# Tail of a fused ViT token, attention and MoE kernel: front pieces moved to another PSUM bank, filler matmuls, earlier expert products and scatters, and a split last expert tile

A Trainium2 kernel in raw Bass, reviewed for correctness before it was run.

## The reference

~~~python
import numpy as np
import jax
import jax.numpy as jnp
def _softmax(x, axis=-1):
    return jax.nn.softmax(x, axis=axis)
def _gelu(x):
    return jax.nn.gelu(x, approximate=True)
def _silu(x):
    return jax.nn.silu(x)
def _sigmoid(x):
    return jax.nn.sigmoid(x)
def _layernorm(x, axis=-1, eps=1e-05):
    m = jnp.mean(x, axis=axis, keepdims=True)
    v = jnp.var(x, axis=axis, keepdims=True)
    return (x - m) / jnp.sqrt(v + eps)
def _scatter_add(tgt, idx, src, axis=0):
    return tgt.at[idx].add(src)
def _segment_sum(src, seg, n):
    return jax.ops.segment_sum(src, seg, n)
kernel_name = 'mk_vit_tower_d1_tok_img512_r4_ed41d7'
def setup_inputs(seed: int=0):
    np.random.seed(seed)
    _w = jnp.asarray
    def _rec_inputs():
        import jax
        import jax.numpy as jnp
        _rk = jax.random.key(seed)
        x = -0.000190493 + 0.999948 * jax.random.normal(jax.random.fold_in(_rk, 1), (64, 2, 104, 104), jnp.float32)
        return x
    x = _rec_inputs()
    def _L0_tok_setup():
        import jax, jax.numpy as jnp
        import numpy as np
        HP = 4
        PATCH = 8
        EPS = 1e-07
        def _shifts(x):
            h, w = (x.shape[2], x.shape[3])
            pad2 = ((0, 0), (0, 0))
            left_up = jnp.pad(x[:, :, HP:, :w - HP], pad2 + ((0, HP), (HP, 0)))
            right_up = jnp.pad(x[:, :, HP:, HP:], pad2 + ((0, HP), (0, HP)))
            left_down = jnp.pad(x[:, :, :h - HP, :w - HP], pad2 + ((HP, 0), (HP, 0)))
            right_down = jnp.pad(x[:, :, :h - HP, HP:], pad2 + ((HP, 0), (0, HP)))
            return (left_up, right_up, left_down, right_down)
        key = jax.random.key(seed)
        k1, k2, k3, k4 = jax.random.split(key, 4)
        B, C, S = (128, 2, 104)
        embed_dim = 128
        x = jax.random.normal(k1, (B, C, S, S), dtype=jnp.float32)
        gamma = 1.0 + 0.05 * jax.random.normal(k2, (10, S, S), dtype=jnp.float32)
        beta = 0.05 * jax.random.normal(k3, (10, S, S), dtype=jnp.float32)
        W = 0.02 * jax.random.normal(k4, (embed_dim, 10, PATCH, PATCH), dtype=jnp.float32)
        b = jnp.zeros((embed_dim,), dtype=jnp.float32)
        return {'x': x, 'gamma': gamma, 'beta': beta, 'W': W, 'b': b}
    _L0_tok_all = _L0_tok_setup()
    _L0_tok_in = {k: v for k, v in _L0_tok_all.items() if k in ('gamma', 'beta', 'W', 'b')}
    del _L0_tok_all
    def _L0_attn_setup():
        import jax, jax.numpy as jnp
        import numpy as np
        HEADS = 8
        DIM_HEAD = 64
        NB_FEATURES = 64
        DIM = 128
        key = jax.random.key(seed)
        ks = jax.random.split(key, 4)
        b, n = (2, 2048)
        x = jax.random.normal(ks[0], (b, n, DIM), jnp.float32)
        Wqkv = jax.random.normal(ks[1], (3 * HEADS * DIM_HEAD, DIM), jnp.float32) / np.sqrt(DIM).astype(np.float32)
        Wout = jax.random.normal(ks[2], (DIM, HEADS * DIM_HEAD), jnp.float32) / np.sqrt(HEADS * DIM_HEAD).astype(np.float32)
        bout = jnp.zeros((DIM,), jnp.float32)
        proj = jax.random.normal(ks[3], (NB_FEATURES, DIM_HEAD), jnp.float32) / np.sqrt(DIM_HEAD).astype(np.float32)
        return {'x': x, 'Wqkv': Wqkv, 'Wout': Wout, 'bout': bout, 'proj': proj}
    _L0_attn_all = _L0_attn_setup()
    _L0_attn_in = {k: v for k, v in _L0_attn_all.items() if k in ('Wqkv', 'Wout', 'bout', 'proj')}
    del _L0_attn_all
    def _L0_ffn_setup():
        import jax, jax.numpy as jnp
        import numpy as np
        B, S, D, F, E, K = (4, 512, 128, 512, 8, 2)
        key = jax.random.key(seed)
        kx, kg, kw, kv, k2 = jax.random.split(key, 5)
        scale = 0.02
        return {'x': jax.random.normal(kx, (B, S, D), dtype=jnp.float32), 'Wg': jax.random.normal(kg, (D, E), dtype=jnp.float32) * scale, 'W': jax.random.normal(kw, (E, D, F), dtype=jnp.float32) * scale, 'V': jax.random.normal(kv, (E, D, F), dtype=jnp.float32) * scale, 'W2': jax.random.normal(k2, (E, F, D), dtype=jnp.float32) * scale}
    _L0_ffn_all = _L0_ffn_setup()
    _L0_ffn_in = {k: v for k, v in _L0_ffn_all.items() if k in ('Wg', 'W', 'V', 'W2')}
    del _L0_ffn_all
    return {'x': x, 'L0_tok_gamma': _L0_tok_in['gamma'], 'L0_tok_beta': _L0_tok_in['beta'], 'L0_tok_W': _L0_tok_in['W'], 'L0_tok_b': _L0_tok_in['b'], 'L0_attn_Wqkv': _L0_attn_in['Wqkv'], 'L0_attn_Wout': _L0_attn_in['Wout'], 'L0_attn_bout': _L0_attn_in['bout'], 'L0_attn_proj': _L0_attn_in['proj'], 'L0_ffn_Wg': _L0_ffn_in['Wg'], 'L0_ffn_W': _L0_ffn_in['W'], 'L0_ffn_V': _L0_ffn_in['V'], 'L0_ffn_W2': _L0_ffn_in['W2']}
def reference(x, L0_tok_gamma, L0_tok_beta, L0_tok_W, L0_tok_b, L0_attn_Wqkv, L0_attn_Wout, L0_attn_bout, L0_attn_proj, L0_ffn_Wg, L0_ffn_W, L0_ffn_V, L0_ffn_W2):
    import jax
    import jax.numpy as jnp
    def _L0_tok_ref(x, gamma, beta, W, b):
        import jax, jax.numpy as jnp
        import numpy as np
        HP = 4
        PATCH = 8
        EPS = 1e-07
        def _shifts(x):
            h, w = (x.shape[2], x.shape[3])
            pad2 = ((0, 0), (0, 0))
            left_up = jnp.pad(x[:, :, HP:, :w - HP], pad2 + ((0, HP), (HP, 0)))
            right_up = jnp.pad(x[:, :, HP:, HP:], pad2 + ((0, HP), (0, HP)))
            left_down = jnp.pad(x[:, :, :h - HP, :w - HP], pad2 + ((HP, 0), (HP, 0)))
            right_down = jnp.pad(x[:, :, :h - HP, HP:], pad2 + ((HP, 0), (0, HP)))
            return (left_up, right_up, left_down, right_down)
        lu, ru, ld, rd = _shifts(x)
        concat = jnp.concatenate((x, lu, ru, ld, rd), axis=1)
        mean = jnp.mean(concat, axis=(1, 2, 3), keepdims=True)
        var = jnp.var(concat, axis=(1, 2, 3), keepdims=True)
        normed = (concat - mean) * jax.lax.rsqrt(var + EPS)
        normed = normed * gamma[None] + beta[None]
        y = jax.lax.conv_general_dilated(normed, W, window_strides=(PATCH, PATCH), padding='VALID', dimension_numbers=('NCHW', 'OIHW', 'NCHW'))
        y = y + b[None, :, None, None]
        B, E = (y.shape[0], y.shape[1])
        y = y.reshape(B, E, -1).transpose(0, 2, 1)
        return y
    def _L0_attn_ref(x, Wqkv, Wout, bout, proj):
        import jax, jax.numpy as jnp
        import numpy as np
        HEADS = 8
        DIM_HEAD = 64
        NB_FEATURES = 64
        DIM = 128
        b, n, _ = x.shape
        scale = DIM_HEAD ** (-0.5)
        qkv = jnp.einsum('bnd,ed->bne', x, Wqkv)
        q, k, v = jnp.split(qkv, 3, axis=-1)
        to_heads = lambda t: t.reshape(b, n, HEADS, DIM_HEAD).transpose(0, 2, 1, 3)
        q = to_heads(q) * scale
        k = to_heads(k)
        v = to_heads(v)
        q_prime = jnp.exp(jnp.einsum('bhnd,fd->bhnf', q, proj))
        k_prime = jnp.exp(jnp.einsum('bhnd,fd->bhnf', k, proj))
        k_sum = k_prime.sum(axis=2)
        D = jnp.einsum('bhnf,bhf->bhn', q_prime, k_sum)
        D_inv = 1.0 / (D + 1e-06)
        context = jnp.einsum('bhmf,bhmd->bhfd', k_prime, v)
        out = jnp.einsum('bhnf,bhfd->bhnd', q_prime, context) * D_inv[..., None]
        out = out.transpose(0, 2, 1, 3).reshape(b, n, HEADS * DIM_HEAD)
        return jnp.einsum('bne,de->bnd', out, Wout) + bout
    def _L0_ffn_ref(x, Wg, W, V, W2):
        import jax, jax.numpy as jnp
        import numpy as np
        B, S, D, F, E, K = (4, 512, 128, 512, 8, 2)
        gate_logits = jnp.einsum('bsd,de->bse', x, Wg)
        topv, topi = jax.lax.top_k(gate_logits, K)
        w = jax.nn.softmax(topv, axis=-1)
        gw = jnp.sum(w[..., None] * jax.nn.one_hot(topi, E, dtype=x.dtype), axis=-2)
        y = jnp.zeros_like(x)
        n_experts = W.shape[0]
        for e in range(n_experts):
            h = jax.nn.silu(jnp.einsum('bsd,df->bsf', x, W[e])) * jnp.einsum('bsd,df->bsf', x, V[e])
            y = y + gw[..., e:e + 1] * jnp.einsum('bsf,fd->bsd', h, W2[e])
        return y
    h = _L0_tok_ref(x, L0_tok_gamma, L0_tok_beta, L0_tok_W, L0_tok_b)
    h = h + _L0_attn_ref(_layernorm(h, axis=-1), L0_attn_Wqkv, L0_attn_Wout, L0_attn_bout, L0_attn_proj)
    h = h + _L0_ffn_ref(_layernorm(h, axis=-1), L0_ffn_Wg, L0_ffn_W, L0_ffn_V, L0_ffn_W2)
    return h
_drawn_inputs = setup_inputs
def setup_inputs(seed=0):
    import zlib
    import numpy as np
    out = dict(_drawn_inputs(seed))
    spreads = {'L0_tok_b': (0.0, 0.1), 'L0_attn_bout': (0.0, 0.1)}
    factors = {'L0_ffn_Wg': 4.482, 'L0_ffn_W': 3.89, 'L0_ffn_V': 3.853, 'L0_ffn_W2': 3.857}
    for name, (base, spread) in spreads.items():
        noise = np.random.default_rng([zlib.crc32(name.encode()), seed]).standard_normal(out[name].shape)
        drawn = base * np.exp(spread * noise) if base else spread * noise
        out[name] = jnp.asarray(drawn.astype(out[name].dtype))
    for name, factor in factors.items():
        out[name] = (out[name] * factor).astype(out[name].dtype)
    return out
~~~

## The kernel before

This version passed the check below.

Parts that the change does not touch are left out, as marked.

~~~python
from contextlib import ExitStack
import numpy as np
import concourse.bass as bass
from concourse import mybir
F32 = mybir.dt.float32
F32R = mybir.dt.float32r
U32 = mybir.dt.uint32
I32 = mybir.dt.int32
ALU = mybir.AluOpType
ACT = mybir.ActivationFunctionType
AX_X = mybir.AxisListType.X
B, C, S = 64, 2, 104
PATCH, HALF = 8, 4
NP1 = S // PATCH
NP2 = NP1 + 1
TOK = NP1 * NP1
D = 128
HEADS, DH, NF = 8, 64, 64
F, E = 512, 8
NTOK = B * TOK
GI = 8
NG = B // GI
R0, R1 = GI * NP1, GI * NP2
NPAIR = B // 2
PT = 2 * TOK
NCH, HEAD = 3, 128
TAIL = TOK - HEAD
COLS, ROWS = divmod(HEAD, NP1)
PLACES = [run for i in range(2) for run in (
    (i, 0, i, 0, COLS, 0, NP1), (i, COLS * NP1, i, COLS, 1, 0, ROWS),
    (2, 64 * i, i, COLS, 1, ROWS, NP1 - ROWS), (2, 64 * i + NP1 - ROWS, i, COLS + 1, NP1 - COLS - 1, 0, NP1))]
QW = 2 * HEAD + 64 + TAIL + 1
NTRASH = 4 * 128
SUMS = 32
PART = TOK // 2 + 2
FIRST = [0, TOK // 2]
NSTAT = 5 * C * S * S
TT = 256
CAP = NTOK + TT
TILES_E = -(-NTOK // TT)
NT = (2 * NTOK) // TT + E
FIRST_TILES, NEARLY_PAIRS = 5, NPAIR - 4
RW = D + 2
QS = DH ** -0.5
_SEGS = dict(ident=128, sel44=R1, sel0=R1, wab=2, mhalf=4, e127=HEADS * HEADS, iota8=8, iotacap=8,
# ... lines 46 to 51 left out
NCONST = _o
NKEPT = SEG["selr"][0]
NEARLY = SEG["e127"][0]
# ... lines 55 to 89 left out
def at_least(eng, sem, value):
    if not (isinstance(value, int) and value <= 0):
        eng.wait_ge(sem, value)
def wait_alone(eng, met, *waits):
    waits = [(q, v if isinstance(v, int) else eng.to_reg(v)) for q, v in waits]
    eng.wait_ge(*met)
    for q, v in waits:
        at_least(eng, q, v)
def build(nc, x, gamma, beta, convw, convb, wqkv, wout, bout, proj, wg, ffw, ffv, ffw2, const, out):
    with ExitStack() as ctx:
        cst = ctx.enter_context(nc.sbuf_tensor("cst", [128, NKEPT], F32))
        counts = ctx.enter_context(nc.sbuf_tensor("counts", [128, E], F32))
        table = ctx.enter_context(nc.sbuf_tensor("table", [1, NT, 3], I32))
        wv_all = ctx.enter_context(nc.sbuf_tensor("wv_all", [128, E, 2, F], F32))
        sorted_rows = nc.dram_tensor("sorted_rows", [E * CAP + TT + NTRASH, RW], F32, kind="Internal").ap()
        bank = [ctx.enter_context(nc.psum_tensor(f"bank{i}", [128, 512], F32)) for i in range(8)]
        tokens(nc, x, gamma, beta, convw, convb, wqkv, wout, bout, proj, wg, ffw, ffv, ffw2, const, out, cst, counts, table,
               wv_all, sorted_rows, bank)
def tokens(nc, x, gamma, beta, convw, convb, wqkv, wout, bout, proj, wg, ffw, ffv, ffw2, const, out, cst, counts, table,
               wv_all, sorted_rows, bank):
    with ExitStack() as ctx:
        def sb(name, shape, dt=F32):
            return ctx.enter_context(nc.sbuf_tensor(name, shape, dt))
        def sem(name):
            return ctx.enter_context(nc.semaphore(name))
# ... lines 115 to 180 left out
        with ExitStack() as images:
            def sb_image(name, shape):
                return images.enter_context(nc.sbuf_tensor(name, shape, F32))
# ... lines 184 to 213 left out
        HALVES = [(0, 7), (7, NP1)]
        S_ = {}
# ... lines 216 to 243 left out
        def steps(eng, step):
            def group(g, first=False, fr=True, par=0):
                for k in range(4):
                    step(4 * g + k, k, g, par, True, not (first and k < 1), not (first and k < 2),
# ... lines 248 to 258 left out
        PIECES = [[(1, 0, 4)], [(0, 0, 4)], [(1, 4, 4)], [(1, 12, 2), (0, 12, 1)], [(0, 4, 4)], [(0, 8, 4)], [(1, 8, 4)]]
        NPIECE = len(PIECES)
        TURN = {1: [None, None, 0, 1], 2: [None, None, 2, 3], 3: [4, 5, 6, None]}
# ... lines 262 to 287 left out
        def _(sp):
# ... lines 289 to 306 left out
            def load_group(g):
# ... lines 308 to 310 left out
                load_edges(sp, g)
            def step(n, k, g, par, a, b, c, d, fr):
                if n == 0:
                    load_group(1)
# ... lines 315 to 361 left out
        def _(pe):
            def image_stats(G):
# ... lines 364 to 366 left out
                pe.matmul(image_sum[:, 2:4], K("sel0")[0:R1], part[:, 0:2], start=True, stop=True
                          ).then_inc(s("imgstat_done"), 1)
            def front_piece(G, f, at_bank=0, ahead=0):
                pe.wait_ge(s("norm_done"), 3 * G + 2 + max(1 - kind for kind, _, _ in PIECES[f]))
                pe.wait_ge(s("pads_normal"), 2 * (G + 1))
# ... lines 372 to 417 left out
            def query_key_weights():
                pe.wait_ge(s("qkv_in"), 16)
                pe.wait_ge(s("pj_copied"), 2)
                for t in range(2):
                    for j in range(4):
                        mm_ = pe.matmul(bank[4 + t][:, 128 * j:128 * j + 128], qkv_raw[:, t, j], pjT, start=True, stop=True)
                    mm_.then_inc(s("qk_mm"), 1)
            def turn_output_weights():
# ... lines 426 to 429 left out
            def output_weights():
                pe.wait_ge(s("wo_copied"), 2)
                pe.wait_ge(s("wv_centred"), 1)
                for jj in range(2):
                    for j in range(2 * jj, 2 * jj + 2):
                        mm_ = pe.matmul(bank[6 + jj][:, 256 * (j % 2):256 * (j % 2) + 256], wv_c[:, j],
                                        woT[:, j].rearrange("p h n -> p (h n)"), start=True, stop=True)
                    mm_.then_inc(s("vo_mm"), 1)
            def gate_mean():
                pe.wait_ge(s("wg_in"), 16)
                pe.wait_ge(s("kept_in"), 16)
                pe.matmul(bank[2][:, 384:384 + E], ones, wg_sb[:], start=True, stop=True).then_inc(s("gate_mean"), 1)
            def step(n, k, g, par, a, b, c, d, fr):
                mb, mc, md = n - 1, n - 2, n - 3
                pb, pc, pd = (k + 1) % 2, k % 2, (k + 1) % 2
                def front(i):
                    if fr and k in TURN and TURN[k][i] is not None:
                        front_piece(g + 1, TURN[k][i])
                def broadcast(j):
                    pe.matmul(bank[(7, 1)[j % 2]][:, 0:PT + 2], pick_head[:, j], rparts[0:104].rearrange("p i t -> p (i t)"),
                              start=True, stop=True).then_inc(s("bc_done"), 1)
                def k_tokens(j):
                    products(bank[4 + j % 2][:, :], lambda a_: xT[:, pb, a_, 128 * j:128 * j + 128], lambda a_: wkp[:, a_]
                             ).then_inc(s("k_mm"), 1)
                def q_feature(j):
                    products(bank[4 + j % 2][:, 0:QW], lambda a_: wqp[:, a_, 128 * j:128 * j + 128],
                             lambda a_: xT[:, pb, a_, 0:QW]).then_inc(s("q_mm"), 1)
                def idle_products(count):
                    for _ in range(count):
                        pe.matmul(bank[0][:, 0:256], ident, cst[:, 0:256], start=True, stop=True)
                def rank():
                    pe.wait_ge(s("before_step"), NCH * (md + 1))
                    if b:
                        pe.wait_ge(s("k_exp"), NCH * mb + 2)
                    pe.matmul(ranks[:, :], whole_numbers[:, 0], before[:].rearrange("p c e -> p (c e)"), start=True, stop=False)
                    pe.matmul(ranks[:, 0:NCH * E], whole_numbers[:, 1], both[:].rearrange("p c e -> p (c e)"), start=False, stop=True
                              ).then_inc(s("rank_done"), 1)
                if n == 1:
# ... lines 468 to 473 left out
                if b:
                    pe.wait_ge(s("xT_low"), mb + 1)
                    at_least(pe, s("k_exp"), NCH * mb)
                    q_feature(0)
# ... lines 478 to 491 left out
                                              qf[:, pc, j, TOK * i + first:TOK * i + first + n_], start=(j == 0), stop=(j == 3))
                    t.then_inc(s("d8_done"), 1)
                if a:
                    pe.wait_ge(s("front_evac"), NPIECE * (g + 1))
                    at_least(pe, s("m_evac"), 4 * (n - 1))
                    for q in range(5):
                        t = pe.matmul(bank[1][:, 0:PT], wct[:, q],
                                      patches[:, par, q, 2 * k:2 * k + 2].rearrange("p b t -> p (b t)"),
                                      start=(q == 0), stop=(q == 4))
                    t.then_inc(s("conv_done"), 1)
                if n == 0:
                    turn_output_weights()
                if b:
                    pe.wait_ge(s("q_exp"), 4 * mb + 1)
                    q_feature(2)
                if n == NPAIR + 1:
                    idle_products(5)
                    expert_tensor(pe, "turn")
                if n == NPAIR + 2:
                    expert_tensor(pe, "first")
                if d and not a and not b:
                    rank()
                if c:
                    pe.wait_ge(s("rden_ready"), mc + 1)
                    broadcast(0)
                if a:
                    pe.wait_ge(s("h1_ready"), n + 1)
                    at_least(pe, s("h2_copied"), n - 2)
                    at_least(pe, s("logit_read"), n - 2)
                    for ch in range(NCH):
                        t = pe.transpose(bank[2][:, D * ch:D * ch + D], chunk(h1T[:, k], ch), ident)
                    t.then_inc(s("h1t_done"), 1)
                if n == 0:
                    query_key_weights()
                    output_weights()
                if b:
                    pe.wait_ge(s("q_exp"), 4 * mb + 2)
                    q_feature(3)
# ... lines 530 to 532 left out
                for j in range(NCH):
                    if b:
                        if j < 2:
                            pe.wait_ge(s("q_exp"), 4 * mb + 3 + j)
                        else:
                            pe.wait_ge(s("k_exp"), NCH * mb + 1)
                        k_tokens(j)
# ... lines 540 to 590 left out
                if b:
# ... lines 592 to 594 left out
                    context_out(1, 1)
            def products(o_, left, right):
                pe.matmul(o_, left(0), right(0), start=True, stop=False)
                pe.matmul(o_, left(0), right(1), start=False, stop=False)
# ... lines 599 to 622 left out
        def _(ve):
# ... lines 624 to 639 left out
            def image_parts(G):
                ve.wait_ge(s("colsum_ready"), 4 * (G + 1))
                sums = colsum[:].rearrange("p (s e) -> p e s", e=2)
                ve.tensor_scalar(part[:, 2:4], sums[:, 0], K("wab")[0:R1, 0:1], None, ALU.mult).then_inc(s("part_a"), 1)
                ve.wait_ge(s("part_a"), G + 1)
                at_least(ve, s("imgstat_done"), G)
# ... lines 646 to 677 left out
            ve.wait_ge(s("gam_copied"), 2)
            def front_piece(G, f, par, at_bank=0):
                ve.wait_ge(s("front_t"), NPIECE * G + f + 1)
                at = 0
# ... lines 682 to 693 left out
                t.then_inc(s("front_evac"), 1)
            def norm_stats(src, which, m, stat, agg):
                for ch in range(NCH):
                    ve.bn_stats(bns[:, which, ch], src(ch)).then_inc(stat, 1)
                wait_alone(ve, setup_met, (stat, NCH * m + NCH))
                for ch in range(NCH):
                    ve.bn_aggr(mv[:, which, ch], bns[:, which, ch]).then_inc(agg, 1)
            for f in range(NPIECE):
                front_piece(0, f, 0, (0, 7)[f % 2])
            ve.wait_ge(s("cbeta_mm"), 1)
            ve.wait_ge(s("convb_in"), 16)
            ve.tensor_scalar(cbeta[:], bank[2][:, 0:TOK], convb_sb[:, 0:1], None, ALU.add).then_inc(s("cbeta_ready"), 1)
            ve.wait_ge(s("cbeta_ready"), 1)
            ve.wait_ge(s("qkv_in"), 16)
# ... lines 708 to 710 left out
            def query_key_weights():
                for t, scale in ((0, QS), (1, 1.0)):
                    ve.wait_ge(s("qk_high"), t + 1)
                    hi, lo = ((wqp, wkp)[t][:, a_] for a_ in range(2))
                    ve.scalar_tensor_tensor(out=lo, in0=bank[4 + t][:, :], scalar=scale, in1=hi.bitcast(F32),
                                            op0=ALU.mult, op1=ALU.subtract).then_inc(s("qk_low"), 1)
            def late_weights():
                ve.tensor_copy(ident_gate[:, 0:D], ident)
                ve.wait_ge(s("kept_in"), 16)
                for which, square in enumerate((ones, tri)):
                    ve.tensor_copy(whole_numbers[:, which], square).then_inc(s("rank_squares"), 1)
                ve.tensor_copy(wvo[:, :, D:], K("e127").rearrange("p (h g) -> p h g", h=HEADS)).then_inc(s("wvo_ready"), 1)
                ve.wait_ge(s("sel_in"), 16)
                ve.tensor_copy(pick_head[:], selr[0:104].rearrange("p (j f) -> p j f", j=4)).then_inc(s("pick_copied"), 1)
                ve.wait_ge(s("gate_mean"), 1)
                ve.scalar_tensor_tensor(out=ident_gate[:, D:], in0=bank[2][:, 384:384 + E], scalar=-1.0 / D, in1=wg_sb[:],
                                        op0=ALU.mult, op1=ALU.add).then_inc(s("gate_centred"), 1)
                ve.wait_ge(s("bout_in"), 16)
            def step(n, k, g, par, a, b, c, d, fr):
                mb, mc, md = n - 1, n - 2, n - 3
                pb, pc, pd = (k + 1) % 2, k % 2, (k + 1) % 2
                half = lambda off: 2 * g + (k + off) // 2
                def front(i):
                    if fr and k in TURN and TURN[k][i] is not None:
                        if TURN[k][i] == 0:
                            at_least(ve, s("conv_done"), 4 * g)
                        front_piece(g + 1, TURN[k][i], 1 - par)
                def normalise(j):
                    ve.wait_ge(s("bc_done"), 4 * mc + j + 1)
                    q = qf[:, pc, j].rearrange("p (i t) -> p i t", i=2)
                    ve.tensor_tensor(q, q, bank[(7, 1)[j % 2]][:, 0:PT + 2].rearrange("p (i t) -> p i t", i=2)[:, :, 0:TOK],
                                     ALU.mult).then_inc(s("qn_done"), 1)
                def scaled_gaps():
                    ve.wait_ge(s("ln2_rstd"), md + 1)
                    ve.tensor_tensor(gaps[:], gap[:], rstd[:, 1], ALU.mult).then_inc(s("gap_ready"), 1)
                def normal_rows():
                    at_least(ve, s(f"scattered{pd}"), 96 * half(-3))
                    for ch in range(NCH):
                        t = ve.tensor_scalar(xrow[:, pd, 0, ch, 0:D], h2[:, pd, ch], mv[:, 1, ch, 0:1],
                                             rstd[:, 1, ch:ch + 1], ALU.subtract, ALU.mult)
                    t.then_inc(s("ln2_x"), 1)
                if n == NPAIR + 1:
                    choose(md)
                if n == NPAIR + 2:
                    choose(md, scaled_gaps)
                    expert_vector(ve, "low_x", 1)
                if c:
                    ve.wait_ge(s("d8_done"), mc + 1)
                    ve.tensor_scalar(dsum[:], bank[7][:, 0:PART], 1e-6, None, ALU.add).then_inc(s("dsum_ready"), 1)
                    ve.wait_ge(s("dsum_ready"), mc + 1)
                    ve.reciprocal(rden[:], dsum[:]).then_inc(s("rden_whole"), 1)
# ... lines 762 to 816 left out
                    normalise(3)
                if d and a:
                    choose(md)
                front(1)
                if a:
                    ve.wait_ge(s("xt_done"), n + 1)
                    ve.memset(xtok[:, pc, :, D - 1:D], 1.0).then_inc(s("x_ones"), 1)
                    ve.wait_ge(s("xT_high"), n + 1)
                    ve.tensor_tensor(xT[:, pc, 1], bank[3][:, 0:NCH * 128], xT[:, pc, 0].bitcast(F32), ALU.subtract
                                     ).then_inc(s("xT_low"), 1)
                if n == 0:
                    late_weights()
                    image_parts(1)
                if n == NPAIR:
                    expert_vector(ve, "weights", range(1))
                if n > NPAIR:
                    place(md, pd, 96 * half(-3))
                if n == NPAIR + 1:
                    expert_vector(ve, "rows", 0)
                if c:
                    ve.wait_ge(s("out_done"), mc + 1)
                    for part, tok in ((heads, slice(0, HEAD)), (tails, slice(HEAD, TOK))):
                        t = ve.scalar_tensor_tensor(out=part(h1T[:, (k + 2) % 4]), in0=by_image(bank[7][:, 0:PT])[:, :, tok],
                                                    scalar=bout_sb[:, 0:1], in1=part(h1T[:, (k + 2) % 4]), op0=ALU.add, op1=ALU.add)
                    t.then_inc(s("attn_added"), 1)
                if d and n <= NPAIR:
                    place(md, pd, 96 * half(-3))
                if n == NPAIR + 1:
                    expert_vector(ve, "weights", range(1, 2))
                if fr and k == 0 and n > 0:
                    image_parts(g + 1)
# ... lines 848 to 867 left out
            def early_table():
# ... lines 869 to 895 left out
                chain(ve.tensor_scalar(early_alike, early_inner, 1.0, 32.0, ALU.is_ge, ALU.mult))
                ve.tensor_scalar(table[:, 0:FIRST_TILES, 0], early_row, float(E * CAP), None, ALU.min).then_inc(s("early_ready"), 1)
                ve.tensor_scalar(table[:, 0:FIRST_TILES, 1], early_owner, float(E - 1), None, ALU.min).then_inc(s("early_ready"), 1)
                ve.tensor_tensor(table[:, 0:FIRST_TILES, 2], K("lag")[0:1], early_alike, ALU.subtract).then_inc(s("early_ready"), 1)
            def choose(m, between=None):
                for ch in range(NCH):
                    t = ve.max_index(topi[:, ch], top[:, ch], logit[:, ch])
# ... lines 903 to 922 left out
            def place(m, p, scattered):
                ve.wait_ge(s("egap_ready"), m + 1)
                at_least(ve, s(f"scattered{p}"), scattered)
                ve.tensor_scalar(esum[:], egap[:], 1.0, None, ALU.add).then_inc(s("esum_ready"), 1)
                ve.wait_ge(s("esum_ready"), m + 1)
                ve.reciprocal(xrow[:, p, 0, :, D], esum[:]).then_inc(s("w0_ready"), 1)
# ... lines 929 to 976 left out
            chain(ve.scalar_tensor_tensor(out=base[:], in0=whole[:], scalar=1.0, in1=alike[:], op0=ALU.is_ge, op1=ALU.mult))
            ve.tensor_scalar(entry[:, 3:4], row[:], float(E * CAP), None, ALU.min).then_inc(s("entry_ready"), 1)
            ve.tensor_tensor(entry[:, 4:5], K("number")[n_, 2:3], base[:], ALU.subtract).then_inc(s("entry_ready"), 1)
            expert_vector(ve, 2)
        @block.scalar
        def _(ac):
# ... lines 983 to 1003 left out
            def image_norm(G, kind):
# ... lines 1005 to 1008 left out
                at_least(ac, s("front_t"), NPIECE * G)
                def scaled(to, src):
                    ac.activation(to, src, ACT.Identity, bias=imgshift[0:rows, l:l + 1], scale=imgrstd[0:rows, l:l + 1]
                                  ).then_inc(s("norm_done"), 1)
# ... lines 1013 to 1048 left out
            def output_weights():
                for jj in range(2):
                    ac.wait_ge(s("vo_mm"), jj + 1)
                    ac.copy(wvo[:, 4 * jj:4 * jj + 4, 0:D], bank[6 + jj][:, :].rearrange("p (h n) -> p h n", h=4)
                            ).then_inc(s("vo_copied"), 1)
            def step(n, k, g, par, a, b, c, d, fr):
                mb, mc, md = n - 1, n - 2, n - 3
                pb, pc, pd = (k + 1) % 2, k % 2, (k + 1) % 2
# ... lines 1057 to 1129 left out
        def _(po):
# ... lines 1131 to 1143 left out
            def step(n, k, g, par, a, b, c, d, fr):
                mb, mc, md = n - 1, n - 2, n - 3
                pb, pc, pd = (k + 1) % 2, k % 2, (k + 1) % 2
                def scatter(chunks, p=pd, which=(0, 1)):
                    for ch in chunks:
                        for j in which:
                            po.indirect_dma_start(sorted_rows, bass.IndirectOffsetOnAxis(sloti[:, p, j, ch:ch + 1], 0),
                                                  xrow[:, p, j, ch], None).then_inc(s(f"scattered{p}"), 16)
                if 3 < n < NPAIR + 2:
                    wait_alone(po, setup_met, (s("sloti_ready"), md), (s("w1_ready"), md), (s("d8_done"), md + 2))
                    scatter(range(1), 1 - pd)
                    scatter(range(1, 2), 1 - pd, (0,))
                if a:
                    wait_alone(po, setup_met, (s("ln1_mv"), NCH * (n + 1)), (s("ln1_x"), n))
                    root(rstd[:, 0], mv[:, 0, :, 1], vare[:, 0], 1e-5, K("mhalf")[:, 0:NCH], s("ln1_vare"), s("ln1_rstd"), n)
                if 3 < n < NPAIR + 2:
                    if not a:
                        po.wait_ge(s(f"scattered{1 - pd}"), 96 * ((md - 1) // 2) + 48)
                    scatter(range(1, 2), 1 - pd, (1,))
                    scatter(range(2, NCH), 1 - pd)
                late = n < NPAIR + 1
                if d:
                    wait_alone(po, setup_met, (s("ln2_x"), md + 1), (s("tok_next"), md))
                    po.tensor_copy(xrow[:, pd, 1, :, 0:D], xrow[:, pd, 0, :, 0:D]).then_inc(s("row_ready"), 1)
                    for j in range(2):
                        po.tensor_copy(xrow[:, pd, j, :, D + 1], tokid[:]).then_inc(s("row_ready"), 1)
                    wait_alone(po, setup_met, (s("row_ready"), 3 * (md + 1)))
                    po.tensor_scalar(tokid[:], tokid[:], float(PT), 1.0, ALU.add, ALU.mult).then_inc(s("tok_next"), 1)
                if d and not late:
                    wait_alone(po, setup_met, (s("sloti_ready"), md + 1), (s("w1_ready"), md + 1))
                    scatter(range(2 if c else 1))
                if c:
                    wait_alone(po, setup_met, (s("ln2_mv"), NCH * (mc + 1)), (s("ln2_x"), mc))
                    root(rstd[:, 1], mv[:, 1, :, 1], vare[:, 1], 1e-5, K("mhalf")[:, 0:NCH], s("ln2_vare"), s("ln2_rstd"), mc)
                if d and not late:
                    wait_alone(po, setup_met, (s("sloti_ready"), md + 1))
                    if not c:
                        scatter(range(1, 2), which=(0,))
                        po.wait_ge(s(f"scattered{pd}"), 96 * (md // 2) + 48)
                        scatter(range(1, 2), which=(1,))
                    scatter(range(2, NCH))
                if fr and k == 0:
                    image_root(g + 1)
            steps(po, step)
            expert_gpsimd(po, "adds")
def experts(nc, ctx, s, met, ffw2, out, K, ident, table, entry, wv_all, sorted_rows, bank):
    def sb(name, shape, dt=F32):
        return ctx.enter_context(nc.sbuf_tensor(name, shape, dt))
    wv = sb("wv", [128, 4, 2, 2, F], F32R)
    w2 = sb("w2", [128, E, 4, D])
    xr = sb("xr", [128, 2, 2, RW])
    meta_ = sb("meta_", [128, 2, 2, 2])
    dest = sb("dest", [128, 2, 2], U32)
    xT = sb("xT_e", [128, 2, 2, TT], F32R)
    sil = sb("sil", [128, 2, TT])
    hid = sb("hid", [128, 2, 4, TT])
    yo = sb("yo", [128, 2, 2, D])
    def steps(step, done=0):
        def run(eng):
            for t in range(done, FIRST_TILES + 1):
                step(t, t // 2, t % 2, t % 4, True, t > 0, True)
            with eng.Fori(0, (NT - FIRST_TILES - 3) // 4) as i:
                for u in range(4):
                    step(4 * i + 6 + u, 2 * i + 3 + u // 2, u % 2, (2 + u) % 4, True, True, True)
            step(NT - 2, NT // 2 - 1, 0, (NT - 2) % 4, True, True, False)
            step(NT - 1, NT // 2 - 1, 1, (NT - 1) % 4, False, True, False)
        return run
    def expert_of(eng, t):
        return eng.value_load(table[0:1, bass.ds(t, 1), 1], min_val=0, max_val=E - 1)
    def sync(sp, what, e):
        if what == "down_weights":
            sp.dma_start(w2[:, e], ffw2[e].rearrange("(c f) d -> f c d", c=4)).then_inc(s("w2_in"), 16)
# ... lines 1216 to 1218 left out
        if what == "row_number":
            return row_number(e)
        def rows(t, h, p, r=None):
            if r is None:
                r = row_number(t)
# ... lines 1224 to 1234 left out
    def tensor(pe, what):
        def turn(t, h, p):
# ... lines 1237 to 1240 left out
            q.then_inc(s("tok_t"), 1)
        def hidden(t, p, w, fc):
            if fc == 0:
                pe.wait_ge(s("xT_low_e"), t + 1)
                pe.wait_ge(s("w_low"), t + 1)
                pe.wait_ge(s("w_high"), t + 1)
            if isinstance(t, int) and t == 0 and fc == 2:
                pe.wait_ge(s("h2_copied"), NPAIR)
                pe.wait_ge(s("logit_read"), NPAIR)
            at_least(pe, s("h_done"), 4 * (t - 1) + fc + 1)
            cols = slice(128 * fc, 128 * fc + 128)
            for m in range(2):
                for w_, x_ in ((0, 0), (0, 1), (1, 0)):
                    q = pe.matmul(bank[fc][:, TT * m:TT * m + TT],
                                  wv[:, w, w_, m, cols], xT[:, p, x_],
                                  start=(w_ + x_ == 0), stop=(w_ == 1))
            q.then_inc(s("hv_done"), 1)
        def down(t, p, e):
            pe.wait_ge(s("h_done"), 4 * t + 4)
            if isinstance(t, int) and t == 0:
                pe.wait_ge(s("w2_in"), 16 * E)
                pe.wait_ge(s("k_exp"), NCH * NPAIR)
            if isinstance(t, int) and t == 1:
                pe.wait_ge(s("rank_read"), NPAIR)
            if isinstance(t, int) and t == FIRST_TILES - 2:
                pe.wait_ge(s("table_ready"), 1)
            at_least(pe, s("y_scaled"), t - 1)
            for a in range(2):
                for fc in range(4):
                    q = pe.matmul(bank[4 + p][:, D * a:D * a + D], hid[:, p, fc, 128 * a:128 * a + 128],
                                  w2[:, bass.ds(e, 1), fc].rearrange("p e n -> p (e n)"), start=(fc == 0), stop=(fc == 3))
            q.then_inc(s("y_done"), 1)
        def turn_table():
            pe.wait_ge(s("entry_ready"), 2)
            pe.wait_ge(s("y_scaled"), 2)
            n = NT - FIRST_TILES
            for at, c in enumerate((3, 0, 4)):
                q = pe.matmul(bank[5][0:1, 128 * at:128 * at + n], entry[:, c:c + 1], ident[0:n, 0:n], start=True, stop=True)
            q.then_inc(s("table_mm"), 1)
        def step(t, h, p, w, more, prev, more2):
            hidden(t, p, w, 0)
            hidden(t, p, w, 1)
            if more:
                turn(t + 1, h + p, 1 - p)
            if isinstance(t, int) and t == FIRST_TILES - 2:
                turn_table()
            if prev:
                down(t - 1, 1 - p, expert_of(pe, t - 1))
            hidden(t, p, w, 2)
            hidden(t, p, w, 3)
        if what == "turn":
            turn(0, 0, 0)
            return
        if what == "first":
            pe.wait_ge(s("early_ready"), 3)
            step(0, 0, 0, 0, True, False, True)
            return
        steps(step, 1)(pe)
        down(NT - 1, 1, expert_of(pe, NT - 1))
    def scalar(ac, what, which=None):
        def high_w(t, w):
            e = expert_of(ac, t)
# ... lines 1303 to 1309 left out
        def step(t, h, p, w, more, prev, more2):
            for fc in range(4):
                if more and fc == 2:
# ... lines 1313 to 1316 left out
                    if more2 and not (isinstance(t, int) and t < 2):
                        high_w(t + 2, (w + 2) % 4)
                ac.wait_ge(s("hv_done"), 4 * t + fc + 1)
                at_least(ac, s("h_done"), 4 * t + fc - 1)
                ac.activation(sil[:, fc % 2], bank[fc][:, 0:TT], ACT.Silu).then_inc(s("silu_done"), 1)
        if what == "weights":
            ac.wait_ge(s("early_ready"), 3)
# ... lines 1324 to 1332 left out
    def vector(ve, what, which=None):
# ... lines 1334 to 1340 left out
        def meta(t, h, p):
            ve.wait_ge(s(f"rows_in{p}"), 16 * (h + 1))
            at_least(ve, s("y_scaled"), t - 1)
            ve.tensor_copy(meta_[:, p], xr[:, p, :, D:]).then_inc(s("meta_done"), 1)
        def low_x(t, p):
            ve.wait_ge(s("xT_high_e"), t + 1)
            ve.tensor_tensor(xT[:, p, 1], bank[6 + p][:, 0:TT], xT[:, p, 0].bitcast(F32), ALU.subtract
                             ).then_inc(s("xT_low_e"), 1)
        def product(t, p, fc):
            ve.wait_ge(s("silu_done"), 4 * t + fc + 1)
            if fc == 0:
                at_least(ve, s("y_done"), t - 1)
            ve.tensor_tensor(hid[:, p, fc], sil[:, fc % 2], bank[fc][:, TT:2 * TT], ALU.mult).then_inc(s("h_done"), 1)
        def scale(t, h, p):
            ve.wait_ge(s("y_done"), t + 1)
            ve.wait_ge(s("meta_done"), t + 1)
            ve.wait_ge(s(f"added{p}"), 32 * h + 16)
            ve.tensor_copy(dest[:, p], meta_[:, p, :, 1])
            for a in range(2):
                q = ve.tensor_scalar(yo[:, p, a], bank[4 + p][:, D * a:D * a + D], meta_[:, p, a, 0:1], None, ALU.mult)
            q.then_inc(s("y_scaled"), 1)
        def read_table():
            n = NT - FIRST_TILES
            ve.wait_ge(s("table_mm"), 1)
            ve.tensor_copy(table[:, FIRST_TILES:].rearrange("o t c -> o c t"),
                           bank[5][0:1, 0:3 * 128].rearrange("o (c t) -> o c t", c=3)[:, :, 0:n]).then_inc(s("table_ready"), 1)
            ve.wait_ge(s("table_ready"), 1)
        def step(t, h, p, w, more, prev, more2):
            if more and not (isinstance(t, int) and t < 1):
                low_w(t + 1, (w + 1) % 4)
            product(t, p, 0)
            product(t, p, 1)
            if isinstance(t, int) and t == FIRST_TILES - 2:
                read_table()
            if more and not (isinstance(t, int) and t < 1):
                low_x(t + 1, 1 - p)
            if prev:
                scale(t - 1, h - 1 + p, 1 - p)
            if more:
                meta(t + 1, h + p, 1 - p)
            product(t, p, 2)
            product(t, p, 3)
        if what == "weights":
            ve.wait_ge(s("weights_in"), 16 * 2 * E)
            for t in which:
                low_w(t, t)
            return
        if what == "rows":
            meta(0, 0, 0)
            low_x(0, 0)
            return
        if what == "low_x":
            low_x(which, which)
            return
        if what in (0, 1):
            step(what, 0, what, what, True, what > 0, True)
            return
        steps(step, what)(ve)
        scale(NT - 1, NT // 2 - 1, 1)
    def gpsimd(po, what):
        def add(t, h, p):
            if not (isinstance(t, int) and t == 0):
                others = po.value_load(table[0:1, bass.ds(t, 1), 2], min_val=16, max_val=16 + 32 * NT)
                wait_alone(po, met, (s("y_scaled"), t + 1), (s(f"added{p}"), 32 * h + 16), (s(f"added{1 - p}"), others))
            else:
                wait_alone(po, met, (s("y_scaled"), t + 1), (s("added0"), 16), (s("added1"), 16))
            for a in range(2):
                po.indirect_dma_start(out, bass.IndirectOffsetOnAxis(dest[:, p, a:a + 1], 0), yo[:, p, a], None,
                                      compute_op=ALU.add).then_inc(s(f"added{p}"), 16)
        if what == "pads":
            pad = K("padrow").rearrange("p (a n) -> p a n", a=2)
            for p in range(2):
                po.dma_start(out[NTOK + 128 * p:NTOK + 128 * p + 128], pad[:, p, 0:D]).then_inc(s(f"added{p}"), 16)
            return
        po.wait_ge(s("early_ready"), 3)
        for t in range(FIRST_TILES):
            add(t, t // 2, t % 2)
        po.wait_ge(s("table_ready"), 1)
        add(FIRST_TILES, FIRST_TILES // 2, FIRST_TILES % 2)
        with po.Fori((FIRST_TILES + 1) // 2, NT // 2) as i:
            add(2 * i, i, 0)
            add(2 * i + 1, i, 1)
        for p in range(2):
            po.wait_ge(s(f"added{p}"), 16 * NT + 16)
    return sync, tensor, scalar, vector, gpsimd
_INS = ["x", "L0_tok_gamma", "L0_tok_beta", "L0_tok_W", "L0_tok_b", "L0_attn_Wqkv", "L0_attn_Wout", "L0_attn_bout",
        "L0_attn_proj", "L0_ffn_Wg", "L0_ffn_W", "L0_ffn_V", "L0_ffn_W2"]
def kernel(**inputs):
    import numpy as _np
    import concourse.bacc as _bacc
    from concourse import mybir as _mybir
    from concourse.bass_utils import run_bass_kernel_spmd as _run
    nc = _bacc.Bacc("TRN2", target_bir_lowering=False, num_devices=1)
    arrays, args = {}, []
    for name in _INS:
        a = _np.ascontiguousarray(inputs[name])
        arrays[f"in_{name}"] = a
        args.append(nc.dram_tensor(f"in_{name}", a.shape, _mybir.dt.from_np(a.dtype), kind="ExternalInput").ap())
    c = constants()
    arrays["in_const"] = c
    args.append(nc.dram_tensor("in_const", c.shape, F32, kind="ExternalInput").ap())
    args.append(nc.dram_tensor("out_rows", (NTOK + TT, D), F32, kind="ExternalOutput").ap())
# ... lines 1443 to 1446 left out
~~~

## The change

The change shortens the stalls where the token pipeline drains into the expert phase, and the one at the very end of the kernel. The fourth front piece of a step goes through bank 3, so it need not wait for the piece before it to leave bank 0. Filler matmuls keep the PE busy during the drain steps, and the first two products of expert tile 0 are taken before the last `place`. In the last expert tile, each half of the down projection gets its own bank and semaphore, so scaling and the accumulating scatter of the first half overlap the matmuls of the second.

~~~diff
--- before.py
+++ after.py
@@ -443,9 +443,13 @@
                 mb, mc, md = n - 1, n - 2, n - 3
                 pb, pc, pd = (k + 1) % 2, k % 2, (k + 1) % 2
                 def front(i):
                     if fr and k in TURN and TURN[k][i] is not None:
-                        front_piece(g + 1, TURN[k][i])
+                        if i == 3:
+                            pe.wait_ge(s("xT_low"), n + 1)
+                            front_piece(g + 1, TURN[k][i], 3, 1)
+                        else:
+                            front_piece(g + 1, TURN[k][i])
                 def broadcast(j):
                     pe.matmul(bank[(7, 1)[j % 2]][:, 0:PT + 2], pick_head[:, j], rparts[0:104].rearrange("p i t -> p (i t)"),
                               start=True, stop=True).then_inc(s("bc_done"), 1)
                 def k_tokens(j):
@@ -503,15 +507,20 @@
                     turn_output_weights()
                 if b:
                     pe.wait_ge(s("q_exp"), 4 * mb + 1)
                     q_feature(2)
+                if n == NPAIR:
+                    idle_products(5)
                 if n == NPAIR + 1:
-                    idle_products(5)
+                    idle_products(9)
                     expert_tensor(pe, "turn")
                 if n == NPAIR + 2:
                     expert_tensor(pe, "first")
+                    idle_products(3)
                 if d and not a and not b:
                     rank()
+                if n == NPAIR + 2:
+                    idle_products(4)
                 if c:
                     pe.wait_ge(s("rden_ready"), mc + 1)
                     broadcast(0)
                 if a:
@@ -733,9 +742,9 @@
                 def front(i):
                     if fr and k in TURN and TURN[k][i] is not None:
                         if TURN[k][i] == 0:
                             at_least(ve, s("conv_done"), 4 * g)
-                        front_piece(g + 1, TURN[k][i], 1 - par)
+                        front_piece(g + 1, TURN[k][i], 1 - par, 3 if i == 3 else 0)
                 def normalise(j):
                     ve.wait_ge(s("bc_done"), 4 * mc + j + 1)
                     q = qf[:, pc, j].rearrange("p (i t) -> p i t", i=2)
                     ve.tensor_tensor(q, q, bank[(7, 1)[j % 2]][:, 0:PT + 2].rearrange("p (i t) -> p i t", i=2)[:, :, 0:TOK],
@@ -828,8 +837,10 @@
                     late_weights()
                     image_parts(1)
                 if n == NPAIR:
                     expert_vector(ve, "weights", range(1))
+                if n == NPAIR + 2:
+                    expert_vector(ve, "products")
                 if n > NPAIR:
                     place(md, pd, 96 * half(-3))
                 if n == NPAIR + 1:
                     expert_vector(ve, "rows", 0)
@@ -1170,18 +1181,20 @@
                     wait_alone(po, setup_met, (s("row_ready"), 3 * (md + 1)))
                     po.tensor_scalar(tokid[:], tokid[:], float(PT), 1.0, ALU.add, ALU.mult).then_inc(s("tok_next"), 1)
                 if d and not late:
                     wait_alone(po, setup_met, (s("sloti_ready"), md + 1), (s("w1_ready"), md + 1))
-                    scatter(range(2 if c else 1))
+                    scatter(range(1))
+                    if c:
+                        scatter(range(1, 2), which=(0,))
                 if c:
                     wait_alone(po, setup_met, (s("ln2_mv"), NCH * (mc + 1)), (s("ln2_x"), mc))
                     root(rstd[:, 1], mv[:, 1, :, 1], vare[:, 1], 1e-5, K("mhalf")[:, 0:NCH], s("ln2_vare"), s("ln2_rstd"), mc)
                 if d and not late:
                     wait_alone(po, setup_met, (s("sloti_ready"), md + 1))
                     if not c:
                         scatter(range(1, 2), which=(0,))
                         po.wait_ge(s(f"scattered{pd}"), 96 * (md // 2) + 48)
-                        scatter(range(1, 2), which=(1,))
+                    scatter(range(1, 2), which=(1,))
                     scatter(range(2, NCH))
                 if fr and k == 0:
                     image_root(g + 1)
             steps(po, step)
@@ -1264,11 +1277,16 @@
                 pe.wait_ge(s("rank_read"), NPAIR)
             if isinstance(t, int) and t == FIRST_TILES - 2:
                 pe.wait_ge(s("table_ready"), 1)
             at_least(pe, s("y_scaled"), t - 1)
+            last = isinstance(t, int) and t == NT - 1
+            if last:
+                pe.wait_ge(s("y_scaled"), NT - 1)
             for a in range(2):
+                if last and a == 1:
+                    q.then_inc(s("y_half"), 1)
                 for fc in range(4):
-                    q = pe.matmul(bank[4 + p][:, D * a:D * a + D], hid[:, p, fc, 128 * a:128 * a + 128],
+                    q = pe.matmul(bank[4 + (1 - p if last and a == 1 else p)][:, D * a:D * a + D], hid[:, p, fc, 128 * a:128 * a + 128],
                                   w2[:, bass.ds(e, 1), fc].rearrange("p e n -> p (e n)"), start=(fc == 0), stop=(fc == 3))
             q.then_inc(s("y_done"), 1)
         def turn_table():
             pe.wait_ge(s("entry_ready"), 2)
@@ -1367,10 +1385,11 @@
             ve.wait_ge(s("table_ready"), 1)
         def step(t, h, p, w, more, prev, more2):
             if more and not (isinstance(t, int) and t < 1):
                 low_w(t + 1, (w + 1) % 4)
-            product(t, p, 0)
-            product(t, p, 1)
+            if not (isinstance(t, int) and t == 0):
+                product(t, p, 0)
+                product(t, p, 1)
             if isinstance(t, int) and t == FIRST_TILES - 2:
                 read_table()
             if more and not (isinstance(t, int) and t < 1):
                 low_x(t + 1, 1 - p)
@@ -1388,24 +1407,37 @@
         if what == "rows":
             meta(0, 0, 0)
             low_x(0, 0)
             return
+        if what == "products":
+            product(0, 0, 0)
+            product(0, 0, 1)
+            return
         if what == "low_x":
             low_x(which, which)
             return
         if what in (0, 1):
             step(what, 0, what, what, True, what > 0, True)
             return
         steps(step, what)(ve)
-        scale(NT - 1, NT // 2 - 1, 1)
+        ve.wait_ge(s("y_half"), 1)
+        ve.wait_ge(s("meta_done"), NT)
+        ve.wait_ge(s("added1"), 32 * (NT // 2 - 1) + 16)
+        ve.tensor_copy(dest[:, 1], meta_[:, 1, :, 1])
+        ve.tensor_scalar(yo[:, 1, 0], bank[5][:, 0:D], meta_[:, 1, 0, 0:1], None, ALU.mult).then_inc(s("half_scaled"), 1)
+        ve.wait_ge(s("y_done"), NT)
+        ve.tensor_scalar(yo[:, 1, 1], bank[4][:, D:2 * D], meta_[:, 1, 1, 0:1], None, ALU.mult).then_inc(s("y_scaled"), 1)
     def gpsimd(po, what):
-        def add(t, h, p):
+        def add(t, h, p, last=False):
             if not (isinstance(t, int) and t == 0):
                 others = po.value_load(table[0:1, bass.ds(t, 1), 2], min_val=16, max_val=16 + 32 * NT)
-                wait_alone(po, met, (s("y_scaled"), t + 1), (s(f"added{p}"), 32 * h + 16), (s(f"added{1 - p}"), others))
+                scaled = (s("half_scaled"), 1) if last else (s("y_scaled"), t + 1)
+                wait_alone(po, met, scaled, (s(f"added{p}"), 32 * h + 16), (s(f"added{1 - p}"), others))
             else:
                 wait_alone(po, met, (s("y_scaled"), t + 1), (s("added0"), 16), (s("added1"), 16))
             for a in range(2):
+                if last and a == 1:
+                    po.wait_ge(s("y_scaled"), NT)
                 po.indirect_dma_start(out, bass.IndirectOffsetOnAxis(dest[:, p, a:a + 1], 0), yo[:, p, a], None,
                                       compute_op=ALU.add).then_inc(s(f"added{p}"), 16)
         if what == "pads":
             pad = K("padrow").rearrange("p (a n) -> p a n", a=2)
@@ -1416,11 +1448,13 @@
         for t in range(FIRST_TILES):
             add(t, t // 2, t % 2)
         po.wait_ge(s("table_ready"), 1)
         add(FIRST_TILES, FIRST_TILES // 2, FIRST_TILES % 2)
-        with po.Fori((FIRST_TILES + 1) // 2, NT // 2) as i:
+        with po.Fori((FIRST_TILES + 1) // 2, NT // 2 - 1) as i:
             add(2 * i, i, 0)
             add(2 * i + 1, i, 1)
+        add(NT - 2, NT // 2 - 1, 0)
+        add(NT - 1, NT // 2 - 1, 1, True)
         for p in range(2):
             po.wait_ge(s(f"added{p}"), 16 * NT + 16)
     return sync, tensor, scalar, vector, gpsimd
 _INS = ["x", "L0_tok_gamma", "L0_tok_beta", "L0_tok_W", "L0_tok_b", "L0_attn_Wqkv", "L0_attn_Wout", "L0_attn_bout",
~~~

## The check

The check is the build for the chip, then a run in the instruction-level simulator with its race detector on. The run must end, and the outputs must be finite and agree with the reference within bounds. The ways it can end:

A. it passes
B. a data race: two accesses to the same memory (SBUF, PSUM or DRAM) that nothing orders, a PSUM bank conflict among them
C. a semaphore race: a wait that different increments can meet, or an increment or clear that is not ordered with a wait and can change what the wait sees
D. deadlock or hang: instructions wait on each other for ever, whether the build finds the cycle, the simulator stops, or the run times out
E. NaN or inf turns up in an output or on the way
F. wrong values: finite, but they differ from the reference by more than the check allows
G. a read of memory that was never written or still holds another tile's data, or an access out of bounds
H. the build refuses the kernel: no space, an operand or instruction that the hardware rules do not allow, or a check of the builder such as low-precision accumulation
I. the chip stops the program with an error

## The review, before the run

**Filler matmuls in the last drain step (least trusted).** `idle_products` is unchanged and writes `bank[0][:, 0:256]`.

- Its old call at `n == NPAIR + 1` stood before `expert_tensor(pe, "turn")`, when bank 0 held nothing live. The five at `n == NPAIR` are similar, because the last conv has already waited for `front_evac`.
- At `n == NPAIR + 2` the calls now follow `expert_tensor(pe, "first")`. That runs `step(0, 0, 0, 0, True, False, True)`, whose `hidden(0, 0, 0, 0)` puts the gate product of tile 0 in `bank[0][:, 0:256]` and the V product in columns 256:512.
- ScalarE reads that gate product with `ac.activation(sil[:, fc % 2], bank[fc][:, 0:TT], ACT.Silu)` after `hv_done >= 1`. VectorE then reads `bank[0][:, 256:512]` in `product(0, 0, 0)`.

For `idle_products(3)` to be safe on bank 0, the PE must wait for `h_done >= 1`, which VectorE gives only after its own wait for `silu_done >= 1`.

- The only `h_done` guard in `hidden` is `at_least(pe, s("h_done"), 4 * (t - 1) + fc + 1)`. At t=0 the values are -3, -2, -1 and 0, so no wait is emitted.
- `fc == 2` waits for `h2_copied` and `logit_read`, which belong to the earlier token work. `turn(1, 0, 1)` concerns rows of tile 1 and bank 7; its opening lines are not shown, but nothing there should depend on tile 0's Silu.
- `prev` is False, so there is no `down` and no wait for `h_done`.

The three fillers therefore have no order against the Silu read of the same bytes. If ScalarE is late, it takes Silu of constants.

The four fillers after `rank()` are no better. `before_step` comes from `choose`, which VectorE runs before `expert_vector(ve, "products")`. They can meet the VectorE read of the other half of bank 0. The Trainium skill's PSUM page counts a PE write and a VectorE read in the same bank and quadrant as a collision, even on disjoint columns.

The next legitimate writer, `hidden(1, ..., 0)`, does wait for `h_done >= 1`. The fillers bypass that protection.

**Bank 3 for front pieces.** The PE waits for `xT_low >= n + 1`. VectorE increments it after reading `bank[3][:, 0:384]`, having itself waited for `xT_high`. Both sides select bank 3 only for `i == 3`, which means pieces 1 and 3. The next transpose into bank 3 appears to follow the evacuation through VectorE order and the layer-norm chain. `ahead=1` looks like the ping-pong setting of the first group.

**Early products.** Taking products 0 and 1 before `place` needs only `hv_done` 1 and 2 and the two Silus. The PE side does not wait for `place`. The ScalarE order is not shown, which leaves a small deadlock risk. `step` skips exactly these two products at t=0, so `h_done` still gains four.

**Scatter split.** Each pair still issues six scatters: one chunk with two, chunk 1 as 1+1, and the last with two. The total stays 96 per pair.

**Last tile.** NT = 84 + 8 = 92.

- The gpsimd loop covers tiles 6 to 89, and 90 and 91 are peeled, so each tile is added once.
- `down(91)` puts half 0 in bank 5 and half 1 in bank 4. It waits for `y_scaled >= 91`, so tile 90 has left bank 4.
- `y_half` is on the last matmul of half 0 and `y_done` on that of half 1. VectorE reads bank 5, then bank 4 after `y_done >= 92`.
- `added1 >= 32*45+16 = 1456` is the pad plus 45 odd tiles, so `dest[:, 1]` and `yo[:, 1]` are free.
- The second scatter waits for `y_scaled >= 92`. The final value is 16*92+16 = 1488 per parity, as before.

**Shapes and numerics.** No operand shape or dtype is new, and the slices stay inside one bank.

Chances: A 8%, B 78%, C 2%, D 5%, E 1%, F 4%, G 1%, H 1%, I 0%.

Forecast: B

## The result

The version failed with a data race.

~~~text
PsumBankConflict: PSUM bank conflict (core 0): Activation READ(bank0) and the earlier PE WRITE(bank0) both use PSUM bank 0, partitions 0-31, and nothing orders them: the earlier instruction is PE instruction #3055 and engine Activation is only synchronized with PE instructions through #3040. Two engines may not access one 2048-byte PSUM bank within the same 32-partition quadrant at the same time, reads included and whether or not their bytes overlap (here partitions 0-127 on PE and 0-127 on Activation): the bank is one single-ported RAM per partition and the hardware does not arbitrate. On trn2 the NEFF runs to completion and NRT reports TRAINIUM_NC_ERROR_TYPE_PSUM_COLLISION (NRT_EXEC_COMPLETED_WITH_ERR, code 1004), a colliding read can return corrupted data and a colliding Activation or DVE write is mostly dropped; measured for every pairing of a PE write, an Activation read or write and a DVE read or write in one block, clean across quadrants and across banks. Order the two with a semaphore wait, or put them on different banks. (neuron-cc's scheduler fences such pairs, in a pass concourse does not run; Tile serializes the accesses to each PSUM bank.)
Prior Instruction I-5201 :  PE Matmult out=[dt.float32@bank0_set:[[512, 128], [1, 256]]] in=[dt.float32@cst_set:[[1095, 128], [1, 256]], dt.float32@cst_set:[[1095, 128], [1, 128]]] start_tensor_calc=True stop_tensor_calc=True tile_size=(128, 128) tile_position=(0, 0) 
Current Instruction I-12306 : ACT Activation wait:S[hv_done]>=1 out=[dt.float32@sil_set:[[512, 128], [1, 256]]] in=[dt.float32@bank0_set:[[512, 128], [1, 256]], 0, 1, 0] func=ActivationFunctionType.Silu  update:S[silu_done]++1
~~~

## The repair

A later version passed the same check. Against the failing version:

~~~diff
--- before.py
+++ after.py
@@ -452,21 +452,21 @@
                 def broadcast(j):
                     pe.matmul(bank[(7, 1)[j % 2]][:, 0:PT + 2], pick_head[:, j], rparts[0:104].rearrange("p i t -> p (i t)"),
                               start=True, stop=True).then_inc(s("bc_done"), 1)
                 def k_tokens(j):
                     products(bank[4 + j % 2][:, :], lambda a_: xT[:, pb, a_, 128 * j:128 * j + 128], lambda a_: wkp[:, a_]
                              ).then_inc(s("k_mm"), 1)
                 def q_feature(j):
                     products(bank[4 + j % 2][:, 0:QW], lambda a_: wqp[:, a_, 128 * j:128 * j + 128],
                              lambda a_: xT[:, pb, a_, 0:QW]).then_inc(s("q_mm"), 1)
-                def idle_products(count):
+                def idle_products(count, at=0):
                     for _ in range(count):
-                        pe.matmul(bank[0][:, 0:256], ident, cst[:, 0:256], start=True, stop=True)
+                        pe.matmul(bank[at][:, 0:256], ident, cst[:, 0:256], start=True, stop=True)
                 def rank():
                     pe.wait_ge(s("before_step"), NCH * (md + 1))
                     if b:
                         pe.wait_ge(s("k_exp"), NCH * mb + 2)
                     pe.matmul(ranks[:, :], whole_numbers[:, 0], before[:].rearrange("p c e -> p (c e)"), start=True, stop=False)
                     pe.matmul(ranks[:, 0:NCH * E], whole_numbers[:, 1], both[:].rearrange("p c e -> p (c e)"), start=False, stop=True
                               ).then_inc(s("rank_done"), 1)
                 if n == 1:
                     pe.wait_ge(s("qk_low"), 2)
@@ -509,23 +509,23 @@
                     pe.wait_ge(s("q_exp"), 4 * mb + 1)
                     q_feature(2)
                 if n == NPAIR:
                     idle_products(5)
                 if n == NPAIR + 1:
                     idle_products(9)
                     expert_tensor(pe, "turn")
                 if n == NPAIR + 2:
                     expert_tensor(pe, "first")
-                    idle_products(3)
+                    idle_products(3, 4)
                 if d and not a and not b:
                     rank()
                 if n == NPAIR + 2:
-                    idle_products(4)
+                    idle_products(4, 4)
                 if c:
                     pe.wait_ge(s("rden_ready"), mc + 1)
                     broadcast(0)
                 if a:
                     pe.wait_ge(s("h1_ready"), n + 1)
                     at_least(pe, s("h2_copied"), n - 2)
                     at_least(pe, s("logit_read"), n - 2)
                     for ch in range(NCH):
                         t = pe.transpose(bank[2][:, D * ch:D * ch + D], chunk(h1T[:, k], ch), ident)
~~~

## Which parts matter

Each of these was run through the same check:

- only the part of the repair at lines 461 to 463 (from `def idle_products(count):`) of the failing version: failed with a data race, as before
- the repair without its part at lines 518 to 518 (from `idle_products(3)`) of the failing version: failed with a data race, as before
- the repair without its part at lines 522 to 522 (from `idle_products(4)`) of the failing version: failed with a data race ("PsumBankConflict: PSUM bank conflict (core 0): PE WRITE(bank0) and the earlier Activation READ(bank0) both use PSUM bank 0, partitions 0-31, and nothing orders them: the earlier instruction is Activation instruction #733 and engine PE is only synchronized with Activation instructions through #729. Two engines may not access one 2048-byte PSUM bank within the same 32-partition quadrant at the same time, reads included and whether or not their bytes overlap (here partitions 0-127 on Activation and 0-127 on PE): the bank is one single-ported RAM per partiti")

## Why

**The fault.** At `n == NPAIR + 2` the change adds fillers after the first expert tile's products:

- `expert_tensor(pe, "first")`, then `idle_products(3)`
- `rank()`, then `idle_products(4)`

`idle_products` writes `bank[0][:, 0:256]`. By then bank 0 is in use. `expert_tensor(pe, "first")` runs `step(0, 0, 0, 0, True, False, True)`, and its `hidden(0, 0, 0, 0)` leaves the gate product of tile 0 in columns 0 to 255. ScalarE reads exactly those bytes with `ac.activation(sil[:, fc % 2], bank[fc][:, 0:TT], ACT.Silu)`, since `TT` is 256.

**Why nothing orders them.** ScalarE waits for `hv_done >= 1`, which says the product is ready. It says nothing about later PE writes. In the other direction the PE would have to wait for `silu_done` or `h_done` before a filler. The guard in `hidden` is `at_least(pe, s("h_done"), 4 * (t - 1) + fc + 1)`. For t = 0 it gives -3, -2, -1 and 0, and `at_least` emits no wait for those. `prev` is False, so `down` adds none either.

**The message.** The prior instruction is a PE matmul of 256 columns of `cst` against 128 columns of `cst`, written to bank 0. Those are the operands of `idle_products`; `hidden` uses `wv` and `xT_e`. The current instruction is the Silu waiting for `hv_done>=1`.

The numbers fit the third filler. If only matmuls are counted, #3040 ends `turn(1, 0, 1)`, `hidden` 2 and 3 take twelve, and the fillers are #3053 to #3055. That reading supposes that ScalarE had already waited for that transpose, in lines left out. It is an inference.

**The repair.** It gives `idle_products` a bank argument and sends both late groups to bank 4.

- The new parameter alone still fails, because its default is bank 0.
- Leaving the three at bank 0 still fails.
- Leaving the four at bank 0 also fails, with the roles turned round: a PE write after an Activation read, with the PE synchronised through #729 and the read at #733.

So both call sites are needed, and the parameter carries them.

This cures the fault rather than silencing the check. The filler results are never used, and the gate product is no longer overwritten. The next printed use of bank 4 is `down(0)`, on the same engine and with `start=(fc == 0)`. The attention products that use bank 4 stand under `if b:`, and their last pair is at n = NPAIR. What orders the last ScalarE read of bank 4 before these fillers is not wholly in the printed lines; the passing check covers it.

**What has no part in it.** The repair leaves the five fillers at `n == NPAIR` and the nine at `n == NPAIR + 1` on bank 0. They precede `hidden(0, 0, 0, 0)` in PE order. The bank 3 front pieces, the early products, the scatter split and the split last tile also stay as they were, and the repaired version passes.

**Not settled.** Whether the VectorE read of columns 256 to 511 in `product(0, 0, 0)` would have been reported too. Keeping bank 0 and waiting for `h_done >= 1` before the late fillers might also work, at the price of a stall (not run).

## On a chip

It could do harm, depending on timing: the Trainium skill's PSUM page says that a PE write and a ScalarE read in one bank and quadrant at once raise a collision error (status 1004) and mostly return wrong data to the reader. By the code, even without an overlap in time a filler that lands before the Silu replaces its operand with finite but wrong numbers. No chip run is shown.

## The review in hindsight

The forecast was right, and so was the place named as least trusted. The deciding step was evaluating the `h_done` guard for t = 0 ("the values are -3, -2, -1 and 0, so no wait is emitted") next to the observation that `hidden(0, 0, 0, 0)` had just filled `bank[0][:, 0:256]`. It also named the pair that the tool reported: the filler write and the Silu read.

One flaw is real but small. For the four fillers after `rank()`, the review argued only from the VectorE read of the other half of the bank. The run that left those four on bank 0 was reported against an Activation read of bank 0, now the earlier access; the printed part of its message does not show the instruction. The Silu argument made for the first three applied unchanged, since nothing printed in `rank()`, its `before_step` wait included, orders the PE after the Silu.

## What to carry to other kernels

Filler matmuls whose results nobody reads still write PSUM. When such a call is moved or repeated, list which bank holds live data at the new place, and look for a wait on its readers before the filler. Evaluate computed guards such as `4 * (t - 1) + fc + 1` at the first trip, where a value of zero or less means no wait at all. If several call sites use the same target, check every one, and check the readers of the new target too: in these runs leaving either of the two late sites on bank 0 still failed, while the earlier sites could stay there.
